# A change to a kernel

A Trainium2 kernel in raw Bass. Each change is traced through the code before it is run; then its result is given, and at the end why.

## The inputs

From the reference program:

~~~python
kernel_name = 'mk_gnn_resnorm_d2_gnn_r8_3cdf98'
~~~

The reference program's inputs, by name, type and shape:

~~~text
x: float32 [12500, 256]
src: int32 [200000]
dst: int32 [200000]
edge_type_64: int32 [200000]
L0_gnn_query_emb: float32 [256]
L0_gnn_Wq: float32 [256, 256]
L0_gnn_bq: float32 [256]
L0_gnn_Wk: float32 [256, 256]
L0_gnn_bk: float32 [256]
L0_gnn_Wv: float32 [256, 256]
L0_gnn_bv: float32 [256]
L0_gnn_rel_w: float32 [64, 64]
L0_gnn_Wo: float32 [256, 256]
L0_gnn_bo: float32 [256]
L0_gnn_gamma: float32 [256]
L0_gnn_beta: float32 [256]
L1_gnn_W1: float32 [256, 256]
L1_gnn_b1: float32 [256]
L1_gnn_W2: float32 [256, 256]
L1_gnn_b2: float32 [256]
L1_gnn_wa1: float32 [256]
L1_gnn_ba1: float32 [1]
L1_gnn_wa2: float32 [256]
L1_gnn_ba2: float32 [1]
~~~

## The kernel

This version passes the check below. Parts that the changes do not touch are left out, as marked.

~~~python
import concourse.bass as bass
from concourse import mybir
from contextlib import ExitStack
fp32 = mybir.dt.float32
bf16 = mybir.dt.bfloat16
i32 = mybir.dt.int32
ALU = mybir.AluOpType
ACT = mybir.ActivationFunctionType
AX = mybir.AxisListType
P = 128
N = 12500
E = 200000
D = 256
H = 4
DH = D // H
R = 64
NB = -(-N // P)
LAST_ROWS = N - (NB - 1) * P
T = -(-E // P)
U = 4
V = 4
TURN = U * V
# ... lines 23 to 28 stand in the diff
BANKS = -(-S // 512)
C = S // P
AW = D + H
XW = D + 4
LOGN = 18
F = (1 << LOGN) // P
NODE_BITS = 14
NODE_MASK = (1 << NODE_BITS) - 1
KEY_BIAS = 1 << 30
PAD_NODE = NB * P - 1
EPS = 1e-5
LOWEST = -1.0e30
assert S % P == 0 and C * P >= T and PAD_NODE >= N and PAD_NODE < (1 << NODE_BITS) and NB <= P
class Serial:
    def __init__(self, eng, sem, per_loop=0):
        self.eng, self.sem, self.per_loop, self.n, self.turn = eng, sem, per_loop, 0, 0
    def __call__(self, ins):
        self.n += 1
        ins.then_inc(self.sem, 1)
        self.eng.wait_ge(self.sem, self.turn + self.n)
    def enter(self, i, per_turn):
        self.turn, self.start, self.per = i * per_turn, self.n, per_turn
    def leave(self, turns):
        assert self.n - self.start == self.per, (self.n, self.start, self.per)
        self.n, self.turn = self.start + self.per * turns, 0
# ... lines 54 to 61 left out
def pairs_and_flips(eng, body, flip):
    rounds = LOGN - 11
    few = 4
    first = NB // 2 - few * rounds
# ... lines 66 to 68 left out
    for r in range(rounds + 1):
        end = first + few * r
# ... lines 71 to 87 left out
def skewed(eng, stages, step=None):
    deepest = max(lag for lag, _ in stages)
    first = -(-(deepest + 4) // 4) * 4
    last = first + (NB - 1 - first) // 4 * 4
    def turn(i, w):
        for lag, stage in stages:
            if not isinstance(i, int) or 0 <= i - lag < NB:
                stage(i - lag, (w - lag) % 4)
    for i in range(first):
        turn(i, i % 4)
    with eng.Fori(first // 4, last // 4) as i:
        if step:
            step.enter(i - first // 4, step.per_loop)
        for w in range(4):
            turn(4 * i + w, w)
        if step:
            step.leave(last // 4 - first // 4)
    for i in range(last, NB + deepest):
# ... lines 106 to 115 stand in the diff
    with ExitStack() as ctx:
        def sb(name, shape, dt=fp32):
            return ctx.enter_context(nc.sbuf_tensor(name, shape, dt))
        def dram(name, shape, dt=fp32):
            return nc.dram_tensor(name, shape, dt, kind="Internal").ap()
        t = {"spent": []}
        t["kv_rows"] = dram("kv_rows", (N, 2 * D))
        t["v_edges"] = dram("v_edges", (S * P, D))
        t["x1_rows"] = dram("x1_rows", (N, D))
        t["xj_rows"] = dram("xj_rows", (N, XW))
        t["what_rows"] = dram("what_rows", (2, S, P), bf16)
        t["other1_in"] = dram("other1_in", (P, S), i32)
        t["local1_in"] = dram("local1_in", (P, S))
        t["places1_in"] = dram("places1_in", (4, S // 4), i32)
        t["sorted_keys"] = dram("sorted_keys", (1 << LOGN,), i32)
        t["node_tab"] = sb("node_tab", [P, NB * AW])
        t["ident"] = sb("ident", [P, P])
        t["ident_h"] = sb("ident_h", [P, P], bf16)
        t["iota"] = sb("iota", [P, P])
        t["ones"] = sb("ones", [P, P])
# ... lines 136 to 142 stand in the diff
        project_and_sort(nc, t, query, wq, bq, wk, bk, wv, bv)
        build_steps(nc, t)
        edge_scores(nc, t, rel_w)
        softmax_numerators(nc, t)
        aggregate(nc, t)
        t["other1"] = sb("other1", [P, S], i32)
        t["local1"] = sb("local1", [P, S])
        t["places1"] = sb("places1", [P, S // 4], i32)
        update_nodes(nc, t, wo, bo, gamma, beta, w1, b1, w2, b2, wa1, ba1, wa2, ba2)
        attend(nc, t)
        finish(nc, t)
def project_and_sort(nc, t, query, wq, bq, wk, bk, wv, bv):
    x, tab, ident, ones = t["x"], t["node_tab"], t["ident"], t["ones"]
    with ExitStack() as ctx:
        def sb(name, shape, dt=fp32):
            return ctx.enter_context(nc.sbuf_tensor(name, shape, dt))
        def sem(name):
            t["spent"].append(ctx.enter_context(nc.semaphore(name)))
            return t["spent"][-1]
# ... lines 162 to 183 left out
        pool_step, dve_step = sem("pool_step"), sem("dve_step")
# ... lines 185 to 196 left out
        block = ctx.enter_context(nc.Block())
        @block.sync
        def _(sp):
# ... lines 200 to 209 left out
            def load(b, u):
                r = rows_of(b)
                sp.dma_start(x_in[u][0:r, :], x[bass.ds(b * P, r), :]).then_inc(x_loaded[u], 16)
# ... lines 213 to 227 left out
        def _(pool):
# ... lines 229 to 242 left out
            pool.sem_inc(consts_set, 1)
# ... lines 244 to 247 left out
            def body(b, u):
                r = rows_of(b)
                pool.wait_ge(evacuated, b + 1)
                pool.dma_start(t["kv_rows"][bass.ds(b * P, r), :], kv_out[u][0:r, :]).then_inc(kv_stored[u], 16)
            block_pairs(pool, body)
            for u in range(2):
                pool.wait_ge(kv_stored[u], NB // 2 * 16)
        @block.scalar
        def _(act):
# ... lines 257 to 276 left out
            def copy_flipped(r):
                for bank in range(4):
                    act.wait_ge(flipped, 4 * r + bank + 1)
                    nc.scalar.activation(keys[0][:, bank * 512:(bank + 1) * 512].bitcast(fp32),
                                         ps_flip[:, bank, :], ACT.Copy).then_inc(flip_copied, 1)
            pairs_and_flips(act, body, copy_flipped)
        @block.tensor
        def _(pe):
# ... lines 285 to 303 left out
                    last = nc.tensor.matmul(o, t["ones_h"][0:3, :], b_parts[:, lo:hi], start=False, stop=True)
                last.then_inc(mm_done, 1)
            transpose(0, 0)
            def flip(r):
                for bank in range(4):
                    pe.wait_ge(to_flip, 4 * r + bank + 1)
# ... lines 310 to 316 left out
        def _(dve):
# ... lines 318 to 345 left out
            for k in range(1, LOGN + 1):
# ... lines 347 to 353 left out
                else:
# ... lines 355 to 358 left out
                    else:
                        for q in range(4):
                            v = z[:, q * F // 4:(q + 1) * F // 4]
                            dve.tensor_scalar(v, v, two_signs[:, k - 12:k - 11], None, ALU.mult).then_inc(to_flip, 1)
# ... lines 363 to 375 left out
            dve.sem_inc(sorted_ready, 1)
def build_steps(nc, t):
    with ExitStack() as ctx:
        def sb(name, shape, dt=fp32):
            return ctx.enter_context(nc.sbuf_tensor(name, shape, dt))
        def sem(name):
            return ctx.enter_context(nc.semaphore(name))
# ... lines 383 to 385 left out
        places = [t["places0"], sb("places1_made", [P, S // 4], i32)]
# ... lines 387 to 398 left out
        before = local[1][:, :].bitcast(bf16).rearrange("q (c k s) -> q c k s", k=2, s=P)
# ... lines 400 to 402 left out
        pads_set, edges_in, pool_step, dve_step = sem("tile_pads"), sem("edges_in"), sem("pool_step2"), sem("dve_step2")
# ... lines 404 to 415 left out
        block = ctx.enter_context(nc.Block())
        @block.sync
        def _(sp):
# ... lines 419 to 426 left out
            sp.dma_start(raw["key"][:, :, :], t["sorted_keys"][0:C * P * P].rearrange("(c q e) -> q c e", q=P, e=P))\
# ... lines 428 to 435 left out
            sp.dma_start(t["places1_in"], places[1][0:P:32, :]).then_inc(stored, 16)
            sp.wait_ge(stored, 5 * 16)
        @block.gpsimd
        def _(pool):
            step = Serial(pool, pool_step)
            for n, pad in zip(names[0], (PAD_NODE, 0, 0)):
                step(nc.gpsimd.memset(raw[n][:, full_c:C, :], pad))
            pool.sem_inc(pads_set, 1)
            step(nc.gpsimd.iota(iota_p[:, :], [[1, P]], base=P, channel_multiplier=0,
                                allow_small_or_imprecise_dtypes=True))
# ... lines 446 to 451 stand in the diff
            act.wait_ge(edges_in, (3 * 3 + 1) * 16)
            for a in arrays[0][1:]:
                nc.scalar.copy(a[:, :, :].bitcast(fp32), a[:, :, :]).then_inc(far_ready, 1)
            for n, (layer, v, chunks) in enumerate(fills):
                if v > 0:
                    into = what[:, 1, :] if v == 2 else other[layer]
                    act.wait_ge(val_ready, n + 1)
                    nc.scalar.copy(into[:, chunks[0] * P:(chunks[-1] + 1) * P].rearrange("p (c s) -> p c s", s=P),
                                   ps_val[n % BANKS][:, 0:len(chunks), :]).then_inc(val_left[n % BANKS], 1)
            for k in range(BANKS):
                act.wait_ge(val_left[k], len(range(k, len(fills), BANKS)))
            act.sem_inc(others_set, 1)
            for n in range(2):
                act.wait_ge(what_turned, n + 1)
                nc.scalar.copy(turned_what[:, n, :, :], ps_what[:, n, 0:C, :]).then_inc(what_copied, 1)
        @block.vector
        def _(dve):
            step = Serial(dve, dve_step)
            dve.wait_ge(ids_set, 1)
            dve.wait_ge(edges_in, (3 * 3 + 1) * 16)
            def find_ends(layer):
                step(dve.tensor_scalar(last_block[:, :], node[layer][:, :, P - 1], 7, None, ALU.logical_shift_right))
                step(dve.tensor_scalar(tile_end[:, :, 1], last_block[:, :], partition[:, 0:1], None, ALU.add))
                step(dve.tensor_scalar(tile_end[:, 1:C, 0], tile_end[:, 0:C - 1, 1], -float(P), None, ALU.add))
                dve.tensor_tensor(before.rearrange("q c k s -> q (c k) s"), t["iota"][:, :].unsqueeze(1).broadcast_to([P, 2 * C, P]),
                                  tile_end[:, :, :].rearrange("q c k -> q (c k)").unsqueeze(2).broadcast_to([P, 2 * C, P]), ALU.is_gt)\
                    .then_inc(before_ready, 1)
                step(dve.tensor_copy(node[layer][:, :, :].bitcast(fp32), node[layer][:, :, :]))
            def find_hits(layer):
                dve.wait_ge(tile_ready, layer + 1)
                if layer:
                    dve.wait_ge(val_ready, len([f for f in fills if f[0] == 0]))
                for k in range(2):
                    step(dve.tensor_scalar(hit[:, :, k, :], ps_tile[:, 0:C, :], partition[:, k:k + 1], None, ALU.is_equal))
                dve.sem_inc(hit_ready, 1)
                step(dve.tensor_tensor(block_row[:, :, :], iota_p[:, :].unsqueeze(1).broadcast_to([P, C, P]), ps_tile[:, 0:C, :],
                                       ALU.subtract))
                dve.sem_inc(tile_left, 1)
            def find_places(layer):
                for n, (l, v, chunks) in enumerate(fills):
                    if l == layer and v == 0:
                        dve.wait_ge(val_ready, n + 1)
                        dve.scalar_tensor_tensor(local[layer][:, chunks[0] * P:(chunks[-1] + 1) * P].rearrange("p (c s) -> p c s", s=P),
                                                 block_row[:, chunks[0]:chunks[-1] + 1, :], -float(P),
# ... lines 496 to 504 stand in the diff
            find_hits(0)
            step(dve.tensor_scalar(raw["key"][:, :, :], raw["key"][:, :, :], NODE_MASK, None, ALU.bitwise_and))
            step(dve.tensor_copy(raw["key"][:, :, :].bitcast(fp32), raw["key"][:, :, :]))
            find_ends(1)
            find_places(0)
            store_places(0)
            for k in range(BANKS):
                dve.wait_ge(val_left[k], len([n for n, f in enumerate(fills) if f[0] == 0 and n % BANKS == k]))
            step(dve.tensor_scalar(what[:, 0, :], local[0][:, :], -1.0, float(P), ALU.max, ALU.min))
            dve.sem_inc(nodes_set, 1)
# ... lines 515 to 519 left out
            dve.sem_inc(places_set, 1)
        @block.tensor
        def _(pe):
            for layer in range(2):
                pe.wait_ge(before_ready, layer + 1)
                if layer:
# ... lines 526 to 529 left out
                        last = nc.tensor.matmul(ps_tile[:, chunks[0]:chunks[-1] + 1, :], t["ones_h"][:, :],
                                                before[:, chunks[0]:chunks[-1] + 1, k, :], start=(k == 0), stop=(k == 1))
                last.then_inc(tile_ready, 1)
                pe.wait_ge(hit_ready, layer + 1)
# ... lines 534 to 551 left out
def edge_scores(nc, t, rel_w):
    with ExitStack() as ctx:
        def sb(name, shape, dt=fp32):
            return ctx.enter_context(nc.sbuf_tensor(name, shape, dt))
        def pb(name, shape, dt=fp32):
            return ctx.enter_context(nc.psum_tensor(name, shape, dt))
        def sem(name):
            return ctx.enter_context(nc.semaphore(name))
# ... lines 560 to 564 left out
        hot = [sb(f"hot{u}", [P, 2, U, P]) for u in range(2)]
# ... lines 566 to 569 left out
        minus_ready, apart_ready, hot_ready = (sem(f"s_{n}") for n in ("minus_ready", "apart_ready", "hot_ready"))
        v_stored, spread_in = [sem(f"s_v_stored{u}") for u in range(RING)], [sem(f"s_spread_in{u}") for u in range(4)]
        picked, picked_used, scored = sem("s_picked"), sem("s_picked_used"), sem("s_scored")
        block = ctx.enter_context(nc.Block())
        @block.sync
        def _(sp):
            sp.dma_start(rel_in[:, :], rel_w).then_inc(weights_in, 16)
            def spread(g):
                if g >= 4:
                    sp.wait_ge(hot_ready, g - 3)
# ... lines 580 to 590 left out
            for u in range(RING):
                sp.wait_ge(v_stored[u], 16 * len(range(u, G, RING)))
        @block.gpsimd
        def _(pool):
            nc.gpsimd.iota(minus_p[:, :], [[1, 1]], base=0, channel_multiplier=-1,
                           allow_small_or_imprecise_dtypes=True).then_inc(minus_ready, 1)
            for g in range(G):
                if g >= RING:
                    pool.wait_ge(scored, g - RING + 1)
                    pool.wait_ge(v_stored[g % RING], 16 * (g // RING))
                for k in range(U):
                    pool.indirect_dma_start(out=rows[g % RING][:, k, :], out_offset=None, in_=t["kv_rows"],
                                            in_offset=bass.IndirectOffsetOnAxis(ap=t["other0"][:, g * U + k:g * U + k + 1], axis=0))\
                        .then_inc(rows_in[g % RING], 16)
        @block.scalar
        def _(act):
            act.wait_ge(weights_in, 16)
            nc.scalar.mul(rel_02[:, :], rel_in[:, :], 0.2).then_inc(rel_ready, 1)
            act.wait_ge(minus_ready, 1)
            for g in range(G):
                act.wait_ge(spread_in[g % 4], 16 * (g // 4 + 1))
                nc.scalar.activation(apart[g % 4][:, :, :, :], apart[g % 4][:, :, :, :], ACT.Abs,
                                     bias=minus_p[:, 0:1]).then_inc(apart_ready, 1)
                act.wait_ge(apart_ready, g + 1)
                if g >= 2:
                    act.wait_ge(picked, g - 1)
                nc.scalar.activation(hot[g % 2][:, :, :, :], apart[g % 4][:, :, :, :], ACT.Relu,
                                     scale=-1.0, bias=t["ones"][:, 0:1]).then_inc(hot_ready, 1)
        @block.vector
        def _(dve):
            for g in range(G):
                key = rows[g % RING][:, :, 0:D]
                by_head = key.rearrange("p k (h d) -> p k h d", h=H)
                dve.wait_ge(picked, g + 1)
                dve.wait_ge(rows_in[g % RING], 16 * U * (g // RING + 1))
                dve.tensor_tensor(by_head, by_head, ps_rel[g % 2][:, :, :].unsqueeze(2).broadcast_to([P, U, H, DH]), ALU.add)\
                    .then_inc(rows_used, 1)
                dve.wait_ge(rows_used, g + 1)
                dve.tensor_tensor(key, key, ps_q[g % 2][:, :, :], ALU.mult).then_inc(picked_used, 1)
                dve.wait_ge(picked_used, g + 1)
                dve.tensor_reduce(t["score"][:, g * U * H:(g + 1) * U * H].rearrange("p (k h) -> p k h", h=H), by_head, AX.X, ALU.add)\
                    .then_inc(scored, 1)
            dve.wait_ge(scored, G)
        @block.tensor
# ... lines 635 to 641 stand in the diff
                for k in range(U):
                    nc.tensor.matmul(ps_rel[g % 2][:, k, :], hot[g % 2][0:R, 1, k, :], rel_02[:, :], start=True, stop=True)
                for k in range(U):
                    last = nc.tensor.matmul(ps_q[g % 2][:, k, :], hot[g % 2][:, 0, k, :],
                                            t["node_tab"][:, bass.ds(blocks[k] * AW, D)], start=True, stop=True)
                last.then_inc(picked, 1)
def softmax_numerators(nc, t):
    with ExitStack() as ctx:
        def sb(name, shape, dt=fp32):
            return ctx.enter_context(nc.sbuf_tensor(name, shape, dt))
        def sem(name):
            return ctx.enter_context(nc.semaphore(name))
        W = S * H
        tab = t["node_tab"]
        y, fwd, bwd = tab[:, 0:W], tab[:, W:2 * W], tab[:, 2 * W:3 * W]
        loc, valid, pen = (tab[:, 3 * W + k * S:3 * W + (k + 1) * S] for k in range(3))
# ... lines 658 to 660 left out
        def by_head(v):
            return v.rearrange("q (c h e) -> q c h e", h=H, e=P)
# ... lines 663 to 666 left out
        ends = sb("ends", [P, 4, C, H])
# ... lines 668 to 677 left out
        less_max, w_turned, w_copied = sem("less_max"), sem("w_turned"), sem("w_copied")
        dve_step, differs_ready, restart_ready = sem("dve_step4"), sem("differs_ready"), sem("restart_ready")
        block = ctx.enter_context(nc.Block())
        @block.tensor
        def _(pe):
# ... lines 683 to 686 left out
            for c in range(C):
                if c >= 2:
                    pe.wait_ge(y_copied, c - 1)
                s = score[:, c * P * H:(c + 1) * P * H].rearrange("p (s h) -> p h s", h=H)
                for h in range(H):
# ... lines 692 to 695 left out
            for k in range(4):
                if k:
                    pe.wait_ge(ends_copied, k)
                for c in range(C):
                    last = nc.tensor.transpose(ps_rows[0:H, c * P:(c + 1) * P], ends[:, k, c, :], ident[:, :])
                last.then_inc(ends_turned, 1)
            pe.wait_ge(carry_ready, 1)
            for k in range(2):
                for c in range(C):
                    last = nc.tensor.transpose(ps_carry[:, k, c, :], carry[k][:, c * P:(c + 1) * P], ident[0:H, 0:H])
            last.then_inc(carry_turned, 1)
            for c in range(C):
                pe.wait_ge(less_max, c + 1)
                if c >= 2:
                    pe.wait_ge(w_copied, c - 1)
# ... lines 711 to 720 stand in the diff
            nc.scalar.copy(loc, ps_rows[:, 0:S]).then_inc(loc_copied, 1)
            for c in range(C):
                act.wait_ge(y_turned, c + 1)
                nc.scalar.copy(by_head(y)[:, c, :, :], ps_y[c % 2][:, :, :]).then_inc(y_copied, 1)
            act.wait_ge(differs_ready, 1)
            nc.scalar.activation(by_head(restart[:, 0:W])[:, :, :, 1:P], differs[:, :, 1:P].unsqueeze(2).broadcast_to([P, C, H, P - 1]),
                                 ACT.Copy, scale=LOWEST).then_inc(restart_ready, 1)
            for k in range(4):
                act.wait_ge(ends_turned, k + 1)
                nc.scalar.copy(rows[k], ps_rows[0:H, 0:S]).then_inc(ends_copied, 1)
            for c in range(C):
                act.wait_ge(w_turned, c + 1)
                nc.scalar.activation(score[:, c * P * H:(c + 1) * P * H].rearrange("p (s h) -> p h s", h=H), ps_y[c % 2][:, :, :],
                                     ACT.Exp).then_inc(w_copied, 1)
            act.wait_ge(w_copied, C)
        @block.vector
        def _(dve):
            step = Serial(dve, dve_step)
            dve.wait_ge(loc_copied, 1)
            step(dve.tensor_scalar(valid, loc, 0.0, None, ALU.is_ge))
            step(dve.scalar_tensor_tensor(valid, loc, float(P - 1), valid, ALU.is_le, ALU.mult))
# ... lines 742 to 745 left out
            dve.tensor_tensor(differs[:, :, 1:P], other[:, :, 1:P], other[:, :, 0:P - 1], ALU.not_equal).then_inc(differs_ready, 1)
            dve.wait_ge(y_copied, C)
# ... lines 748 to 753 left out
            for k, edge, none in ((2, P - 1, 2.0), (3, 0, 1.0)):
                shape = [P, C, H]
                at = by_edge(loc)[:, :, edge:edge + 1].broadcast_to(shape)
# ... lines 757 to 759 left out
            dve.sem_inc(ends_ready, 1)
# ... lines 761 to 765 left out
            for k, shift in ((0, 0), (1, 1)):
                step(dve.tensor_tensor(reach[:, :], first_node[:, :], cont[:, shift:shift + S], ALU.mult))
                step(dve.tensor_scalar(reach[:, :], reach[:, :], 1.0, -LOWEST, ALU.subtract, ALU.mult))
                if k == 0:
                    step(dve.tensor_tensor_scan(leave_end[:, :], reach[:, :], leave_end[:, :], LOWEST, ALU.add, ALU.max))
                else:
                    step(dve.tensor_tensor_scan(leave_start[:, ::-1], reach[:, ::-1], leave_start[:, ::-1], LOWEST, ALU.add, ALU.max))
            step(dve.tensor_scalar(cont[:, :], cont[:, :], 1.0, -LOWEST, ALU.subtract, ALU.mult))
            step(dve.memset(carry[0][:, 0:1], LOWEST))
            step(dve.memset(carry[1][:, S - 1:S], LOWEST))
            step(dve.tensor_tensor(carry[0][:, 1:S], leave_end[:, 0:S - 1], cont[:, 1:S], ALU.add))
            step(dve.tensor_tensor(carry[1][:, 0:S - 1], leave_start[:, 1:S], cont[:, 1:S], ALU.add))
            dve.sem_inc(carry_ready, 1)
            dve.wait_ge(carry_turned, 1)
            for k, edge in ((0, 0), (1, P - 1)):
                step(dve.tensor_copy(ends[:, k, :, :], by_head(y)[:, :, :, edge]))
                step(dve.tensor_tensor(by_head(y)[:, :, :, edge], by_head(y)[:, :, :, edge], ps_carry[:, k, :, :], ALU.max))
            step(dve.tensor_tensor_scan(fwd, restart[:, 0:W], y, LOWEST, ALU.add, ALU.max))
            step(dve.tensor_tensor_scan(bwd[:, ::-1], restart[:, W:0:-1], y[:, ::-1], LOWEST, ALU.add, ALU.max))
            for k, edge in ((0, 0), (1, P - 1)):
                step(dve.tensor_copy(by_head(y)[:, :, :, edge], ends[:, k, :, :]))
            step(dve.tensor_tensor(fwd, fwd, bwd, ALU.max))
# ... lines 788 to 795 stand in the diff
            return ctx.enter_context(nc.sbuf_tensor(name, shape, dt))
        def sem(name):
            return ctx.enter_context(nc.semaphore(name))
# ... lines 799 to 814 stand in the diff
        def _(pool):
            for spent in t["spent"]:
# ... lines 817 to 869 stand in the diff
            return ctx.enter_context(nc.sbuf_tensor(name, shape, dt))
        def ring(name, shape):
            return [sb(f"{name}{u}", shape) for u in range(4)]
        def pb(name, shape):
            return ctx.enter_context(nc.psum_tensor(name, shape, fp32))
        def sem(name):
            return ctx.enter_context(nc.semaphore(name))
        tab, ident, ones_h = t["node_tab"], t["ident"], t["ones_h"]
# ... lines 878 to 897 left out
        dve_step, pool_step = sem("dve_step6"), sem("pool_step6")
        dve_turn, b_parts_in, steps_in = sem("n_turn"), sem("n_b_parts_in"), sem("n_steps_in")
        block = ctx.enter_context(nc.Block())
        @block.sync
        def _(sp):
# ... lines 903 to 913 left out
            def load_v(b, s):
# ... lines 915 to 917 left out
                sp.dma_start(v_in[s][0:r, :], t["kv_rows"][bass.ds(b * P, r), D:2 * D]).then_inc(v_loaded[s], 16)
            def load_x(b, s):
# ... lines 920 to 922 left out
                sp.dma_start(x_in[s][0:r, :], t["x"][bass.ds(b * P, r), :]).then_inc(x_loaded[s], 16)
            def store_x1(b, s):
                r = rows_of(b)
                sp.wait_ge(normed[1], b + 1)
                sp.dma_start(t["x1_rows"][bass.ds(b * P, r), :], x1[s][0:r, :]).then_inc(x1_stored[s], 16)
            def store_xj(b, s):
                r = rows_of(b)
                sp.wait_ge(xj_ready, b + 1)
                sp.dma_start(t["xj_rows"][bass.ds(b * P, r), :], xj[s][0:r, :]).then_inc(xj_stored[s], 16)
# ... lines 932 to 938 left out
        def _(pool):
            step = Serial(pool, pool_step, 4 * 2)
            for s in range(4):
                nc.gpsimd.memset(xj[s][:, D:XW], 0.0).then_inc(pads_set, 1)
            nc.gpsimd.memset(eps[:, :], EPS).then_inc(pads_set, 1)
            nc.gpsimd.memset(zero[:, :], 0.0).then_inc(pads_set, 1)
            pool.wait_ge(weights_in, 12 * 16)
            split_exactly(nc.gpsimd, step, b_row, b_part, b_rest)
            for k in range(3):
                pool.dma_start(b_parts[k:k + 1, :], b_part[k]).then_inc(b_parts_in, 16)
            def affine(b, s):
                pool.wait_ge(normed[0], b + 1)
                step(nc.gpsimd.tensor_tensor(z[s][:, :], y[s][:, :], wide["gamma"][:, :], ALU.mult))
                step(nc.gpsimd.tensor_tensor(z[s][:, :], z[s][:, :], wide["beta"][:, :], ALU.add))
                nc.gpsimd.tensor_tensor(z[s][:, :], z[s][:, :], x_in[s][:, :], ALU.add).then_inc(z_ready, 1)
            skewed(pool, [(4, affine)], step)
        @block.scalar
        def _(act):
# ... lines 957 to 973 left out
            def copy_x1_t(b, s):
                act.wait_ge(x1_turned, b + 1)
                nc.scalar.copy(x1_t[s][:, :, :], ps_t[1][:, :, :]).then_inc(x1_t_ready, 1)
            def copy_msg_t(b, s):
                act.wait_ge(msg_turned, b + 1)
                nc.scalar.copy(msg_t[s][:, :, :], ps_t[0][:, :, :]).then_inc(msg_t_ready, 1)
# ... lines 980 to 986 left out
        def _(pe):
# ... lines 988 to 1003 left out
            def project_x1(b, s):
# ... lines 1005 to 1009 left out
                nc.tensor.matmul(ps_h[s % 2][:, :], ones_h[0:3, :], b_parts[:, D:3 * D], start=False, stop=True).then_inc(h_ready, 1)
            def project_msg(b, s):
# ... lines 1012 to 1016 left out
                nc.tensor.matmul(ps_o[s % 2][:, :], ones_h[0:3, :], b_parts[:, 0:D], start=False, stop=True).then_inc(o_ready, 1)
            skewed(pe, [(2, turn_msg), (3, project_msg), (6, turn_x1), (7, project_x1)])
        @block.vector
        def _(dve):
# ... lines 1021 to 1023 left out
            def stats(k):
                def f(b, s):
# ... lines 1026 to 1033 left out
                    dve.sem_inc(dve_turn, 1)
                    dve.bn_aggr(m[:, 8 + 2 * k:10 + 2 * k], m[:, 24:30]).then_inc(var_ready[k], 1)
                return f
            def scale(k):
                def f(b, s):
# ... lines 1039 to 1041 left out
                    dve.scalar_tensor_tensor(m[:, 21 + 2 * k:22 + 2 * k], m[:, 8 + 2 * k:9 + 2 * k], -1.0, m[:, 20 + 2 * k:21 + 2 * k],
                                             ALU.mult, ALU.mult).then_inc(scale_ready[k], 1)
                return f
            def message(b, s):
                m, acc = small[s], tab[:, bass.ds(b * AW, D)]
# ... lines 1047 to 1053 left out
                dve.scalar_tensor_tensor(msg[s][:, :], v_in[s][:, :], m[:, 0:1], msg[s][:, :], ALU.mult, ALU.add).then_inc(msg_ready, 1)
            def scores(b, s):
# ... lines 1056 to 1063 left out
                dve.tensor_tensor(xj[s][:, D:D + 1], small[s][:, 33:34], ba[:, 1:2], ALU.add).then_inc(xj_ready, 1)
            skewed(dve, [(4, stats(0)), (1, message), (4, scale(0)), (5, stats(1)), (8, scores), (5, scale(1))], step)
            dve.wait_ge(xj_ready, NB)
def attend(nc, t):
    with ExitStack() as ctx:
        def sb(name, shape, dt=fp32):
            return ctx.enter_context(nc.sbuf_tensor(name, shape, dt))
        def sem(name):
            return ctx.enter_context(nc.semaphore(name))
        tab = t["node_tab"]
        rows = [sb(f"t_rows{u}", [P, U, XW]) for u in range(RING)]
        hot = [sb(f"t_hot{u}", [P, U, P]) for u in range(4)]
# ... lines 1076 to 1081 left out
        ps_sum = [ctx.enter_context(nc.psum_tensor(f"ps_xsum{u}", [P, U, D], fp32)) for u in range(2)]
        rows_in = [sem(f"t_rows_in{u}") for u in range(RING)]
        hot_ready, turned, turned_copied, a1_ready = sem("t_hot_ready"), sem("t_turned"), sem("t_turned_copied"), sem("t_a1_ready")
        logit_ready, att_ready, hot_att_ready, summed, added = sem("logit_ready"), sem("att_ready"), sem("hot_att_ready"), sem("t_summed"), sem("t_added")
        block = ctx.enter_context(nc.Block())
        @block.gpsimd
        def _(pool):
            for g in range(G):
                if g >= RING:
                    pool.wait_ge(summed, g - RING + 1)
                for k in range(U):
                    pool.indirect_dma_start(out=rows[g % RING][:, k, :], out_offset=None, in_=t["xj_rows"],
                                            in_offset=bass.IndirectOffsetOnAxis(ap=t["other1"][:, g * U + k:g * U + k + 1], axis=0))\
                        .then_inc(rows_in[g % RING], 16)
        @block.scalar
        def _(act):
            def weigh(g):
                act.wait_ge(logit_ready, g + 1)
                nc.scalar.activation(att[g % 2][:, :], logit[g % 2][:, :], ACT.Sigmoid).then_inc(att_ready, 1)
                act.wait_ge(att_ready, g + 1)
                if g >= 2:
                    act.wait_ge(summed, g - 1)
                for k in range(U):
                    last = nc.scalar.activation(hot_att[g % 2][:, k, :], hot[g % 4][:, k, :], ACT.Copy, scale=att[g % 2][:, k:k + 1])
                last.then_inc(hot_att_ready, 1)
            for g in range(G):
                act.wait_ge(turned, g + 1)
                if g >= 2:
                    act.wait_ge(a1_ready, g - 1)
                nc.scalar.copy(node_hot[g % 2][:, :, :], ps_hot[:, :, :]).then_inc(turned_copied, 1)
                if g:
                    weigh(g - 1)
            weigh(G - 1)
        @block.vector
        def _(dve):
            def encode(g):
                if g >= 4:
                    dve.wait_ge(hot_att_ready, g - 3)
                local = t["local1"][:, g * U:(g + 1) * U].unsqueeze(2).broadcast_to([P, U, P])
                dve.tensor_tensor(hot[g % 4][:, :, :], t["iota"][:, :].unsqueeze(1).broadcast_to([P, U, P]), local, ALU.is_equal)\
                    .then_inc(hot_ready, 1)
            def add_logits(g):
                dve.wait_ge(rows_in[g % RING], 16 * U * (g // RING + 1))
                dve.wait_ge(a1_ready, g + 1)
                dve.tensor_tensor(logit[g % 2][:, :], ps_a1[g % 2][:, :], rows[g % RING][:, :, D], ALU.add).then_inc(logit_ready, 1)
            def add(g):
                blocks = blocks_of(nc, dve, t["places1"], g)
                dve.wait_ge(summed, g + 1)
                for k in range(U):
                    acc = tab[:, bass.ds(blocks[k] * AW, D)]
                    if g * U + k:
                        dve.wait_ge(added, g * U + k)
                    dve.tensor_tensor(acc, acc, ps_sum[g % 2][:, k, :], ALU.add).then_inc(added, 1)
# ... lines 1135 to 1144 left out
            dve.wait_ge(added, G * U)
        @block.tensor
        def _(pe):
            def turn_hot(g):
                pe.wait_ge(hot_ready, g + 1)
# ... lines 1150 to 1154 left out
            def sum_up(g):
                pe.wait_ge(hot_att_ready, g + 1)
                if g >= 2:
                    pe.wait_ge(added, (g - 1) * U)
                for k in range(U):
                    last = nc.tensor.matmul(ps_sum[g % 2][:, k, :], hot_att[g % 2][:, k, :], rows[g % RING][:, k, 0:D], start=True, stop=True)
                last.then_inc(summed, 1)
            turn_hot(0)
            for g in range(G):
                blocks = blocks_of(nc, pe, t["places1"], g)
# ... lines 1165 to 1176 left out
def finish(nc, t):
    with ExitStack() as ctx:
        def ring(name, shape):
            return [ctx.enter_context(nc.sbuf_tensor(f"{name}{u}", shape, fp32)) for u in range(4)]
        def sem(name):
            return ctx.enter_context(nc.semaphore(name))
        tab = t["node_tab"]
# ... lines 1184 to 1186 left out
        var_ready, std_ready, scale_ready, normed, dve_step = sem("f_var"), sem("f_std"), sem("f_scale"), sem("f_normed"), sem("f_dve_step")
        dve_turn = sem("f_turn")
        block = ctx.enter_context(nc.Block())
        @block.sync
        def _(sp):
            def load(b, s):
                if not early(b, 4):
                    sp.wait_ge(var_ready, b - 3)
                r = rows_of(b)
                sp.dma_start(x1[s][0:r, :], t["x1_rows"][bass.ds(b * P, r), :]).then_inc(loaded[s], 16)
            def store(b, s):
                r = rows_of(b)
                sp.wait_ge(normed, b + 1)
                sp.dma_start(t["out"][bass.ds(b * P, r), :], y[s][0:r, :]).then_inc(stored[s], 16)
            skewed(sp, [(0, load), (4, store)])
            for s in range(4):
                sp.wait_ge(stored[s], 16 * len(range(s, NB, 4)))
        @block.scalar
        def _(act):
            act.wait_ge(eps_set, 1)
            def sqrt(b, s):
                act.wait_ge(var_ready, b + 1)
                nc.scalar.activation(small[s][:, 8:9], small[s][:, 7:8], ACT.Sqrt, bias=eps[:, 0:1]).then_inc(std_ready, 1)
            def normalise(b, s):
                act.wait_ge(scale_ready, b + 1)
                nc.scalar.activation(y[s][:, :], y[s][:, :], ACT.Identity, scale=small[s][:, 9:10], bias=small[s][:, 10:11]).then_inc(normed, 1)
            skewed(act, [(3, normalise), (2, sqrt)])
        @block.vector
        def _(dve):
            dve.memset(eps[:, :], EPS).then_inc(eps_set, 1)
            step = Serial(dve, dve_step, 4 * 3)
            def stats(b, s):
# ... lines 1219 to 1224 left out
                dve.sem_inc(dve_turn, 1)
                dve.bn_aggr(m[:, 6:8], m[:, 0:6]).then_inc(var_ready, 1)
            def scale(b, s):
# ... lines 1228 to 1230 left out
                dve.scalar_tensor_tensor(m[:, 10:11], m[:, 6:7], -1.0, m[:, 9:10], ALU.mult, ALU.mult).then_inc(scale_ready, 1)
# ... lines 1232 to 1249 left out
~~~

## The check

Each version is built for the chip and then run in the instruction-level simulator with its race detector on. The run must end, and the outputs must be finite and agree with the reference within bounds. A version can fail by a data race, a semaphore race, a deadlock, NaN or inf, wrong values, a read of memory that it has not written, or a refusal by the build. The simulator fills memory that was never written with NaN and refuses most reads of bytes that still belong to an earlier tile. The race detector takes semaphore waits and drains, with what follows from them, as order. Queue order serves between TensorE's matmuls and transposes, except in the row-tile case below; on another engine it does not order a compute instruction's write after an earlier compute instruction's read, whatever the distance. It also counts as data races, when nothing orders them, two engines on one PSUM bank and 32-partition quadrant, reads included; two matmuls from different row tiles of one tiling mode into one bank and quadrant; and two Pool instructions in which different Q7 cores both read or both write the same 16 partitions, the cores being counted from each operand's start partition. A wait on an engine's compute instruction covers its earlier compute instructions. Most reads of SBUF or PSUM bytes last written under another tensor's name are refused, padding included.

## Change 1, to the kernel above

~~~diff
--- before.py
+++ after.py
@@ -23,6 +23,7 @@
 LAG = 2
 RING = 6
 DEEP = 8
+ACCS = 4
 G = -(-(T + NB - 1) // TURN) * V
 QUARTER = G // 4
 S = G * U
@@ -106,10 +107,10 @@
         turn(i, i % 4)
 def rows_of(b):
     return LAST_ROWS if isinstance(b, int) and b == NB - 1 else P
-def blocks_of(nc, eng, places, g):
-    at = (g % QUARTER) * U
+def blocks_of(nc, eng, places, g, first=0, highest=NB - 1):
+    at = (g % QUARTER) * U + first
     return nc.values_load_multi_w_load_instructions(
-        places[g // QUARTER * 32:g // QUARTER * 32 + 1, at:at + U], engines=[eng.engine], min_val=0, max_val=NB - 1,
+        places[g // QUARTER * 32:g // QUARTER * 32 + 1, at:at + U], engines=[eng.engine], min_val=0, max_val=highest,
         skip_runtime_bounds_check_because="the merged order of tiles and blocks ends at the last block")[1]
 def gnn_kernel(nc, x, src, dst, edge_type, query, wq, bq, wk, bk, wv, bv, rel_w, wo, bo, gamma, beta,
                w1, b1, w2, b2, wa1, ba1, wa2, ba2, out):
@@ -136,7 +137,7 @@
         t["ones_h"] = sb("ones_h", [P, P], bf16)
         t["other0"] = sb("other0", [P, S], i32)
         t["local0"] = sb("local0", [P, S])
-        t["places0"] = sb("places0", [P, S // 4], i32)
+        t["places0"] = sb("places0", [P, S // 4 + 2], i32)
         t["score"] = sb("score", [P, S * H])
         t["a1_tab"] = sb("a1_tab", [P, NB])
         t["x"], t["src"], t["dst"], t["edge_type"], t["out"] = x, src, dst, edge_type, out
@@ -446,6 +447,8 @@
             step(nc.gpsimd.iota(partition[:, :], [[P, 2]], base=0, channel_multiplier=1,
                                 allow_small_or_imprecise_dtypes=True))
             step(nc.gpsimd.memset(tile_end[:, 0, 0:1], -1.0))
+            step(nc.gpsimd.memset(t["places0"][:, 0:S // 4 + 1], -1))
+            step(nc.gpsimd.memset(t["places0"][:, S // 4 + 1:S // 4 + 2], NB))
             pool.sem_inc(ids_set, 1)
         @block.scalar
         def _(act):
@@ -496,9 +499,13 @@
                                                  ps_val[n % BANKS][:, 0:len(chunks), :], ALU.mult, ALU.add).then_inc(val_left[n % BANKS], 1)
             def store_places(layer):
                 row = block_row[:, :, :].rearrange("p c s -> p (c s)")
+                around = 1 - layer
                 for quarter in range(4):
-                    step(dve.tensor_copy(places[layer][32 * quarter:32 * quarter + 1, :],
-                                         row[32 * quarter:32 * quarter + 1, quarter * S // 4:(quarter + 1) * S // 4]))
+                    first = max(0, quarter * S // 4 - around)
+                    end = min(S, (quarter + 1) * S // 4 + around)
+                    into = first - quarter * S // 4 + around
+                    step(dve.tensor_copy(places[layer][32 * quarter:32 * quarter + 1, into:into + end - first],
+                                         row[32 * quarter:32 * quarter + 1, first:end]))
             find_ends(0)
             step(dve.tensor_scalar(node[1][:, :, :], raw["key"][:, :, :], NODE_BITS, NODE_MASK,
                                    ALU.logical_shift_right, ALU.bitwise_and))
@@ -635,7 +642,7 @@
         def _(pe):
             pe.wait_ge(rel_ready, 1)
             for g in range(G):
-                blocks = blocks_of(nc, pe, t["places0"], g)
+                blocks = blocks_of(nc, pe, t["places0"], g, 1)
                 pe.wait_ge(hot_ready, g + 1)
                 if g >= 2:
                     pe.wait_ge(picked_used, g - 1)
@@ -711,10 +718,6 @@
                 for h in range(H):
                     last = nc.tensor.transpose(ps_y[c % 2][:, h, :], by_head(y)[:, c, h, :], ident[:, :])
                 last.then_inc(w_turned, 1)
-        @block.gpsimd
-        def _(pool):
-            pool.wait_ge(less_max, 1)
-            nc.gpsimd.memset(tab[:, 2 * W:], 0.0)
         @block.scalar
         def _(act):
             act.wait_ge(loc_turned, 1)
@@ -788,8 +791,6 @@
             for c in range(C):
                 cols = slice(c * P * H, (c + 1) * P * H)
                 dve.tensor_tensor(y[:, cols], y[:, cols], fwd[:, cols], ALU.subtract).then_inc(less_max, 1)
-            dve.wait_ge(less_max, C)
-            dve.memset(fwd, 0.0)
 def aggregate(nc, t):
     with ExitStack() as ctx:
         def sb(name, shape, dt=fp32):
@@ -799,16 +800,19 @@
         tab = t["node_tab"]
         hot = [sb(f"a_hot{u}", [P, U, P]) for u in range(2)]
         terms = [sb(f"a_terms{u}", [P, U, AW]) for u in range(DEEP)]
-        ps_sum = [ctx.enter_context(nc.psum_tensor(f"ps_sum{u}", [P, U, 512], fp32)) for u in range(2)]
+        nothing = sb("nothing", [1, 1], bf16)
+        bank_at, begin_at, end_at, close_at = (sb(f"a_{n}", [P, S // 4], i32) for n in ("bank_at", "begin_at", "end_at", "close_at"))
+        other_at = sb("a_other_at", [P, S // 4], i32)
+        ps_acc = ctx.enter_context(nc.psum_tensor("ps_acc", [P, (ACCS + 2) * 512], fp32))
         rows_in, weighed = [sem(f"a_rows_in{u}") for u in range(DEEP)], sem("a_weighed")
-        hot_ready, weights_ready, summed, added = sem("a_hot_ready"), sem("a_weights_ready"), sem("a_summed"), sem("a_added")
-        cleared = sem("a_cleared")
+        hot_ready, weights_ready, summed, kept = sem("a_hot_ready"), sem("a_weights_ready"), sem("a_summed"), sem("a_kept")
+        banks_set, dve_step = sem("a_banks_set"), sem("a_dve_step")
         block = ctx.enter_context(nc.Block())
         @block.sync
         def _(sp):
             for g in range(G):
                 if g >= DEEP:
-                    sp.wait_ge(summed, g - DEEP + 1)
+                    sp.wait_ge(summed, (g - DEEP + 1) * U)
                 sp.dma_start(terms[g % DEEP][:, :, 0:D],
                              t["v_edges"][g * U * P:(g + 1) * U * P, :].rearrange("(k p) d -> p k d", p=P)).then_inc(rows_in[g % DEEP], 16)
         @block.gpsimd
@@ -817,53 +821,77 @@
                 pool.sem_clear(spent)
         @block.scalar
         def _(act):
-            for g in range(G):
+            def weights(g):
                 if g >= DEEP:
-                    act.wait_ge(summed, g - DEEP + 1)
+                    act.wait_ge(summed, (g - DEEP + 1) * U)
                 nc.scalar.copy(terms[g % DEEP][:, :, D:AW],
                                t["score"][:, g * U * H:(g + 1) * U * H].rearrange("p (k h) -> p k h", h=H))\
                     .then_inc(weights_ready, 1)
+            weights(0)
+            weights(1)
+            act.wait_ge(banks_set, 1)
+            for g in range(G):
+                if g + 2 < G:
+                    weights(g + 2)
+                blocks = blocks_of(nc, act, t["places0"], g, 1)
+                ends = blocks_of(nc, act, end_at, g, 0, (ACCS + 1) * 512)
+                for k in range(U):
+                    act.wait_ge(summed, g * U + k + 2)
+                    if g or k:
+                        act.wait_ge(kept, g * U + k)
+                    nc.scalar.copy(tab[:, bass.ds(blocks[k] * AW, AW)], ps_acc[:, bass.ds(ends[k], AW)]).then_inc(kept, 1)
+            act.wait_ge(kept, G * U)
         @block.vector
         def _(dve):
-            def weigh(g):
+            step = Serial(dve, dve_step)
+            here, last, after = (t["places0"][:, k:k + S // 4] for k in (1, 0, 2))
+            def encode(g):
                 if g >= 2:
-                    dve.wait_ge(summed, g - 1)
+                    dve.wait_ge(summed, (g - 1) * U)
                 local = t["local0"][:, g * U:(g + 1) * U].unsqueeze(2).broadcast_to([P, U, P])
                 dve.tensor_tensor(hot[g % 2][:, :, :], t["iota"][:, :].unsqueeze(1).broadcast_to([P, U, P]), local, ALU.is_equal)\
                     .then_inc(hot_ready, 1)
+            step(dve.tensor_scalar(bank_at[:, :], here, ACCS - 1, 9, ALU.bitwise_and, ALU.logical_shift_left))
+            step(dve.tensor_scalar(other_at[:, :], last, ACCS - 1, 9, ALU.bitwise_and, ALU.logical_shift_left))
+            for at, beside, bank, idle in ((begin_at, last, bank_at, ACCS * 512), (end_at, after, bank_at, (ACCS + 1) * 512),
+                                           (close_at, last, other_at, ACCS * 512)):
+                step(dve.tensor_tensor(at[:, :], here, beside, ALU.not_equal))
+                step(dve.scalar_tensor_tensor(at[:, :], bank[:, :], float(-idle), at[:, :], ALU.add, ALU.mult))
+                step(dve.tensor_scalar(at[:, :], at[:, :], float(idle), None, ALU.add))
+            step(dve.memset(nothing[:, :], 0.0))
+            step(dve.memset(ps_acc[:, (ACCS + 1) * 512:(ACCS + 1) * 512 + AW], 0.0))
+            dve.sem_inc(banks_set, 1)
+            for g in range(G):
+                encode(g)
                 dve.wait_ge(rows_in[g % DEEP], 16 * (g // DEEP + 1))
                 weight = t["score"][:, g * U * H:(g + 1) * U * H].rearrange("p (k h) -> p k h", h=H)
                 by_head = terms[g % DEEP][:, :, 0:D].rearrange("p k (h d) -> p k h d", h=H)
                 dve.tensor_tensor(by_head, by_head, weight.unsqueeze(3).broadcast_to([P, U, H, DH]), ALU.mult).then_inc(weighed, 1)
-            def add(g):
-                blocks = blocks_of(nc, dve, t["places0"], g)
-                dve.wait_ge(summed, g + 1)
-                for k in range(U):
-                    acc = tab[:, bass.ds(blocks[k] * AW, AW)]
-                    if g * U + k:
-                        dve.wait_ge(added, g * U + k)
-                    dve.tensor_tensor(acc, acc, ps_sum[g % 2][:, k, 0:AW], ALU.add).then_inc(added, 1)
-            dve.memset(tab[:, 0:S * H], 0.0).then_inc(cleared, 1)
-            dve.wait_ge(cleared, 1)
-            for g in range(G):
-                if g >= LAG:
-                    add(g - LAG)
-                weigh(g)
-            for g in range(G - LAG, G):
-                add(g)
-            dve.wait_ge(added, G * U)
+            dve.wait_ge(weighed, G)
         @block.tensor
         def _(pe):
+            def mark(at, start):
+                return nc.tensor.matmul(ps_acc[:, bass.ds(at + AW, 1)], t["ones_h"][0:1, :], nothing[:, :], start=start, stop=not start)
+            pe.wait_ge(banks_set, 1)
+            mark(ACCS * 512, True)
             for g in range(G):
+                banks = blocks_of(nc, pe, bank_at, g, 0, (ACCS - 1) * 512)
+                begins = blocks_of(nc, pe, begin_at, g, 0, ACCS * 512)
+                closes = blocks_of(nc, pe, close_at, g, 0, ACCS * 512)
                 pe.wait_ge(hot_ready, g + 1)
                 pe.wait_ge(weights_ready, g + 1)
                 pe.wait_ge(weighed, g + 1)
-                if g >= 2:
-                    pe.wait_ge(added, (g - 1) * U)
                 for k in range(U):
-                    last = nc.tensor.matmul(ps_sum[g % 2][:, k, 0:AW], hot[g % 2][:, k, :], terms[g % DEEP][:, k, :],
-                                            start=True, stop=True)
-                last.then_inc(summed, 1)
+                    s = g * U + k
+                    if s >= ACCS:
+                        pe.wait_ge(kept, s - ACCS + 1)
+                    if s:
+                        mark(closes[k], False)
+                    mark(begins[k], True)
+                    nc.tensor.matmul(ps_acc[:, bass.ds(banks[k], AW)], hot[g % 2][:, k, :], terms[g % DEEP][:, k, :],
+                                     start=False, stop=False).then_inc(summed, 1)
+            mark(ACCS * 512, False)
+            mark(banks[U - 1], False).then_inc(summed, 1)
 def update_nodes(nc, t, wo, bo, gamma, beta, w1, b1, w2, b2, wa1, ba1, wa2, ba2):
     with ExitStack() as ctx:
         def sb(name, shape, dt=fp32):
~~~

### Trace

1. Hunks in order.
 - `ACCS = 4`.
 - `blocks_of` gains `first` and `highest`.
 - `places0` grows to `S // 4 + 2` columns.
 - Pool gains two memsets of `places0`.
 - `store_places` shifts layer 0 by one column and copies a neighbour on each side.
 - `edge_scores` reads `places0` with `first=1`.
 - `softmax_numerators` loses the Pool memset of `tab[:, 2 * W:]`, the DVE wait on `less_max` and the memset of `fwd`.
 - `aggregate` swaps `ps_sum` for `ps_acc` (6 banks), adds `nothing` and five index tables, and has semaphores `summed` (per step), `kept`, `banks_set`, `dve_step`. ACT now writes `tab`, DVE only encodes and weighs, and PE accumulates across steps with `mark` matmuls.

2. Constants. NB = 98, T = 1563, T+NB-1 = 1660, G = 104*4 = 416, S = 1664, C = 13, QUARTER = 104, S//4 = 416, AW = 260.

3. `places0` has 418 columns, rows 0, 32, 64, 96 in use. With layer 0, `around` = 1.
 - Quarter 0: first 0, end 417, into 1, columns 1..417; column 0 stays -1.
 - Quarter 1: first 415, end 833, into 0, columns 0..417.
 - Quarter 3: first 1247, end 1664, into 0, columns 0..416; column 417 stays NB = 98.
 - Layer 1: `around` 0, into 0, 416 columns, as before.

 The memsets run before `pool.sem_inc(ids_set, 1)`, each inside `step`, and DVE opens with `dve.wait_ge(ids_set, 1)`. The copies therefore follow them, and every byte of all 128 partitions is written.

4. Index readers. The printed readers are `edge_scores` and `aggregate`; both use `first=1` or the slices at 1, 0, 2. For g = 415, `at` = 103*4+1 = 413, columns 413..416: in range. The index tables use first 0, columns 412..415 of 416: in range.

5. Table values. `begin_at`: `not_equal` gives 0 or 1, then (bank - 2048)*flag + 2048, so the bank offset if the block changes and 2048 otherwise. `end_at` idles at 2560 and `close_at` at 2048. The declared maxima 1536, 2048, 2560 fit. The -1 in column 0 gives (-1 & 3)<<9 = 1536, also legal. Bitwise steps on int32 are exact by the Trainium skill's raw-bit rules, and the other values are far under 2^24. All are same-quadrant SBUF operands, 4-byte aligned.

6. Does every block of `tab` get written now that the memsets are gone? The step table is a staircase: `tile_end` is last block plus tile number, `block_row` is index minus tile, so the block rises by 0 or 1 per step. It starts at 0 (`tile_end` seeded -1) and ends at 97. Each of the 98 blocks has an end step, and 98*260 columns are all of `node_tab`. At non-end steps ACT copies the zeros of bank 5 into the block; the end step, ordered behind by `act.wait_ge(kept, ...)`, writes the real sum last. Coverage holds.

7. Does accumulation start clean? `mark(begins[k], True)` is a start matmul on column bank+260. The Trainium skill's PSUM page says `first_mm` clears the bits of the whole 2 KiB bank over the quadrants written; M = 128 covers all four. The first data matmul with `start=False` then overwrites columns 0..259, later ones add. On unchanged blocks the start lands in idle bank 4 (offset 2048), which no one reads. Column 260 lies outside ACT's 260 columns. Pairing: idle is opened before the loop, and each step closes one and opens the same one, or closes the old bank and opens the new. The two final marks close idle and the last bank.

8. Row tiles: `mark` has K = 1, the data K = 128, into one bank. Is that a row-tile race? The listed race needs two row tiles of one tiling mode. Marks all start at partition 0, and data uses the whole array, so no two row tiles of one mode meet. The projection's `ones_h[0:3, :]` matmul with `start=False` follows wider ones into the same output in the same way.

9. Bank conflict, PE against ACT. Block B ends at step s. ACT waits `summed` >= s+2, so step s+1 has completed, including its `mark(closes)` on B's bank. PE next touches that bank when block B+4 begins, step s+4 or later. That step waits `kept` >= (s+4)-4+1 = s+1, so ACT's copy s is done. The margin is exact and sufficient. Bank 5 is written only by DVE before `banks_set`, and PE never writes it.

10. Deadlock check. ACT step s needs PE step s+1; PE step s+1 needs `kept` >= s-2, ACT step s-3: no cycle. At g's last k, ACT needs group g+1's first step, whose weights were copied earlier (`weights(g + 2)` runs at the head of loop g). `weights(g+2)` waits (g-5)*4, long past. DVE `encode(g)` waits (g-1)*4, finished groups up to g-2, which frees `hot[g % 2]`. The DMA waits (g-7)*4, freeing `terms[g % 8]`. Last ACT step 1663 needs 1665: 1664 data increments plus the final mark's one. It is met.

11. Removed waits in softmax. Could ACT's `tab` writes race with DVE's reads of `fwd` or PE's of `y`? ACT ends on `w_copied` >= C; those copies follow `w_turned`, and PE waited `less_max` >= 13. ACT is therefore behind both. The later ACT writes need nothing more.

12. New operands. `nothing` is written by DVE inside `step` before `banks_set`, and PE waits for it. ACT's register loads of `end_at` follow `act.wait_ge(banks_set, 1)`. ACT and DVE may touch PSUM with fp32. Space in `aggregate`: persistent about 146 KB, terms 33280, hot 4096, tables 8320, near 192000 bytes against about 208 KiB. PSUM uses 6 of 8 banks. Register-held PSUM output offsets are new; each actual access stays in one bank (0..260 of 512). How the builder allots twelve PE registers per group is unseen.

13. Weighing. No fault was met. The riskiest access is PE's restart of a bank ACT may still read; `pe.wait_ge(kept, s - ACCS + 1)` closes it. The remaining doubt is the builder's treatment of dynamic PSUM addresses and registers. The forecast is a pass.

Verdict before the run: it passes the check (chance of passing: 77 in 100).

### Result

The version passed the check. It also gave the right result on a Trainium2 chip.

## Why change 1 passed

A near version failed with a data race:

~~~text
RaceCondition: Single-core race (core 0)
WRITE(node_tab) without proper synchronization with prior op WRITE(node_tab) which is Activation instruction #1334, but this WRITE is only synchronized with Activation instructions through #1331.
Prior Instruction I-34159 : ACT TensorCopy out=[dt.float32@node_tab_set:R[Activation_tmp_34168][[25480, 128], [1, 260]]] in=[dt.float32@ps_acc_set:R[Activation_tmp_34162][[3072, 128], [1, 260]]]  update:S[a_kept]++1
Current Instruction I-34171 : ACT TensorCopy out=[dt.float32@node_tab_set:R[Activation_tmp_34180][[25480, 128], [1, 260]]] in=[dt.float32@ps_acc_set:R[Activation_tmp_34174][[3072, 128], [1, 260]]]  update:S[a_kept]++1
~~~

From that version to this one:

~~~diff
--- before.py
+++ after.py
@@ -838,4 +838,6 @@
                 for k in range(U):
                     act.wait_ge(summed, g * U + k + 2)
+                    if g or k:
+                        act.wait_ge(kept, g * U + k)
                     nc.scalar.copy(tab[:, bass.ds(blocks[k] * AW, AW)], ps_acc[:, bass.ds(ends[k], AW)]).then_inc(kept, 1)
             act.wait_ge(kept, G * U)
@@ -889,4 +891,5 @@
                     nc.tensor.matmul(ps_acc[:, bass.ds(banks[k], AW)], hot[g % 2][:, k, :], terms[g % DEEP][:, k, :],
                                      start=False, stop=False).then_inc(summed, 1)
+            mark(ACCS * 512, False)
             mark(banks[U - 1], False).then_inc(summed, 1)
 def update_nodes(nc, t, wo, bo, gamma, beta, w1, b1, w2, b2, wa1, ba1, wa2, ba2):
~~~

The easiest place to break is the write of `tab` by ACT. Every step copies 260 columns into its block. A non-end step copies the zeros of the bank at 2560, and the end step copies the sum, so consecutive steps of one block overwrite the same bytes and the last must win. `act.wait_ge(kept, g * U + k)` makes copy s wait for all s earlier copies.

The near version lacks that line. Its copies waited only on `summed`. Through `pe.wait_ge(kept, s - ACCS + 1)` that reaches back three copies: `summed` at s+2 covers PE step s+1, which needed `kept` at s-2. The message fits the missing wait on `kept`: two ACT copies into `node_tab` at register-held addresses, the later one synchronised through #1331 while the prior one is #1334. The rule is the check's: queue order on ACT is not taken as order. The message confirms it for two writes.

The other differing line, `mark(ACCS * 512, False)`, closes the idle bank's group. The message says nothing of it, and no run with only that line missing is shown.

Banks are reused safely. A block that ends at step s is copied after `summed` reaches s+2, and its bank restarts at s+4 at the earliest, after `kept` reaches s+1.

The trace in hindsight. The forecast was right. Step 6 decided it: it named the zero copies and the end copy into one block and closed them with the wait on `kept`, the line that the near version lacked. Steps 7 and 10 counted the final marks, and step 9's bank margin recounts correctly.

Step 1 is false in "DVE only encodes and weighs": DVE also builds the index tables and zeroes the bank at 2560. Step 7's "each step closes one" does not hold for step 0, which only opens a bank, since `if s:` skips the close.

Step 6's staircase and step 8's comparison with the projection's wider matmuls rest partly on left-out lines. The passes settle the doubt about register-held PSUM offsets and the twelve PE registers for this kernel.

To carry over. When a running add becomes repeated overwrites of one block at register-held addresses, check that each write waits for the previous write on its own engine; a wait on the producer may reach only several copies back.
